# A change to a kernel

A Trainium2 kernel in raw Bass. Each change is traced through the code before it is run; then its result is given, and at the end why.

## The inputs

From the reference program:

~~~python
kernel_name = 'mk_decoder_preln_d2_seqx_r8_2d64e8'
~~~

The reference program's inputs, by name, type and shape:

~~~text
x: float32 [32, 64, 128]
ctx_512: float32 [32, 64, 64]
itok_BxS2xS_0_7: int32 [32, 64, 64]
L0_attn_wq: float32 [128, 128]
L0_attn_bq: float32 [128]
L0_attn_wk: float32 [128, 128]
L0_attn_bk: float32 [128]
L0_attn_wv: float32 [128, 128]
L0_attn_bv: float32 [128]
L0_attn_wo: float32 [128, 128]
L0_attn_bo: float32 [128]
L0_xattn_Wq: float32 [128, 1024]
L0_xattn_Wk: float32 [64, 1024]
L0_xattn_Wv: float32 [64, 1024]
L0_xattn_Wo: float32 [1024, 128]
L0_xattn_bo: float32 [128]
L0_ffn_W1: float32 [128, 32]
L0_ffn_b1: float32 [32]
L0_ffn_W2: float32 [32, 8]
L0_ffn_b2: float32 [8]
L0_ffn_Wa: float32 [8, 128, 512]
L0_ffn_Wb: float32 [8, 512, 128]
L1_attn_Wq: float32 [128, 128]
L1_attn_Wk: float32 [128, 128]
L1_attn_Wv: float32 [128, 128]
L1_attn_Wo: float32 [128, 128]
L1_attn_norm_w: float32 [16]
L1_xattn_proj_in: float32 [8, 256, 128]
L1_xattn_proj_out: float32 [8, 128, 256]
L1_ffn_Wr: float32 [128, 16]
L1_ffn_br: float32 [16]
L1_ffn_W1: float32 [16, 128, 512]
L1_ffn_W3: float32 [16, 128, 512]
L1_ffn_W2: float32 [16, 512, 128]
L1_ffn_gamma: float32 [16, 128]
L1_ffn_beta: float32 [16, 128]
~~~

## The kernel

This version passes the check below. Parts that the changes do not touch are left out, as marked.

~~~python
from contextlib import ExitStack
import numpy as np
import concourse.bass as bass
from concourse import mybir
from concourse.alu_op_type import AluOpType as ALU
ACT = mybir.ActivationFunctionType
AX = mybir.AxisListType
F32 = mybir.dt.float32
I32 = mybir.dt.int32
U32 = mybir.dt.uint32
F32R = mybir.dt.float32r
B, S, D = 32, 64, 128
P = 128
T = B * S // P
EPS = 1e-5
H0, DH0 = 16, 8
HX, DX = 16, 64
CD = 64
JX = HX * CD // P
# ... lines 20 to 24 left out
CAP = T * P
SPARE_ROW = E1 * CAP
IDLE = K1 * B * S
CONST_WIDTHS = [P, P + H0, H1, P, P, E1, SLOTS, E1, K1 * T, 1]
G = 4
GROUPS = T // G
WHOLE = -(-((GROUPS - 1) * G * P * K1 - E1 * (P - 1)) // P)
PIECE = 2
ANSWERS = 4
PIECES = T // PIECE
# ... lines 35 to 41 stand in the diff
        self.sem, self.unit, self.n = sem, unit, 0
    def on(self, instruction):
        instruction.then_inc(self.sem, self.unit)
        self.n += self.unit
        return self.n
class NormSemaphores:
    def __init__(self, sem, name):
        self.moments, self.root, self.normed = sem(f"{name}_moments"), sem(f"{name}_root"), sem(f"{name}_normed")
        self.turned, self.moved = sem(f"{name}_turned"), sem(f"{name}_moved")
class Norm:
    def __init__(self, sems, base, buffers, turn, h_of, hT_of, rounds=False):
        self.h, self.stat, self.mv, self.ve, self.rstd = buffers
        self.turn, self.h_of, self.hT_of, self.rounds = turn, h_of, hT_of, rounds
        self.moments, self.root = sems.moments, sems.root
        self.normed, self.turned, self.moved, self.base = sems.normed, sems.turned, sems.moved, base
def build(nc, a, out):
# ... lines 58 to 61 left out
    with ctx:
        def sem(name):
            return ctx.enter_context(nc.semaphore(name))
        def sb(name, shape, dt=F32, at=None):
            return (at or ctx).enter_context(nc.sbuf_tensor(name, shape, dt))
        def twice(name, shape, dt=F32, at=None):
            return [sb(f"{name}{u}", shape, dt, at) for u in range(2)]
        def row(src, parts=P):
            return src.rearrange("(o n) -> o n", o=1).to_broadcast([parts, src.shape[0]])
        PE, DVE, ACTE, POOL, SP = nc.tensor, nc.vector, nc.scalar, nc.gpsimd, nc.sync
        banks = ctx.enter_context(nc.psum_tensor("banks", [P, 8, 512], F32))
        bank = [banks[:, k, :] for k in range(8)]
        X = sb("X", [P, T, D])
        HT2 = sb("HT2", [P, 2, T * P])
        HT, HT_low = (HT2[:, k, :].rearrange("p (t n) -> p t n", t=T) for k in range(2))
        consts = sb("consts", [P, a["consts"].shape[1]])
        cut = iter(np.cumsum([0] + CONST_WIDTHS).tolist())
        ident, same_head0, head_of1, causal, before, ids, slot_start, first_rows, places_of, idle_place = (
            consts[:, c:c + w] for c, w in zip(cut, CONST_WIDTHS))
        neghalf = sb("neghalf", [P, H1])
        hT = twice("hT", [P, P])
        o_tok, oT = twice("o_tok", [P, D]), twice("oT", [P, P])
        norm_sets = [tuple(twice(f"{name}_{k}_", [P, w]) for name, w in (("h", D), ("stat", 6), ("mv", 2), ("ve", 1), ("rstd", 1)))
# ... lines 85 to 87 left out
        narrow_mem = sb("narrow_mem", [P, 2 * E0 * F0])
        wza = narrow_mem[:, 0:E0 * F0].rearrange("p (e f) -> p e f", e=E0)
        wzb = narrow_mem[:, E0 * F0:].rearrange("p (e c d) -> p e c d", e=E0, d=D)
        w2e = narrow_mem[:].rearrange("p (e d) -> p e d", d=D)
        wpi, wpo = sb("wpi", [P, EX, FX]), sb("wpo", [P, EX, CX, D])
        rw1, rw2, rb1, rb2 = sb("rw1", [P, R0]), sb("rw2", [R0, E0]), sb("rb1", [R0, 1]), sb("rb2", [B, E0])
        wqk1, wv1, wo1, nw1 = sb("wqk1", [P, 2, D]), sb("wv1", [P, D]), sb("wo1", [P, 2, D]), sb("nw1", [P, 1])
        wr, br = sb("wr", [P, E1]), sb("br", [P, E1])
        chosen, weight = sb("chosen", [P, T, S], I32), sb("weight", [P, T, CD])
        picked, gate = sb("picked", [P, G, S]), sb("gate", [P, T, EX])
        ghid = twice("ghid", [P, C0, G * P])
        wz = ExitStack()
        wza_high, wza_low = sb("wza_high", [P, E0 * F0], at=wz), sb("wza_low", [P, E0 * F0], at=wz)
# ... lines 101 to 107 stand in the diff
        w1a = ExitStack()
        wqT, wkT, wvT = (sb(n, [P, JX, P], at=w1a) for n in ("wqT", "wkT", "wvT"))
# ... lines 110 to 118 stand in the diff
        w3 = ExitStack()
        rh, zl, one = sb("rh", [R0, B], at=w3), sb("zl", [B, E0], at=w3), sb("one", [B, 1], at=w3)
        best, share0 = sb("best", [B, 8], at=w3), sb("share0", [B, K0, S], at=w3)
        best_at, best_atf, zone_start = sb("best_at", [B, 8], U32, at=w3), sb("best_atf", [B, 8], at=w3), sb("zone_start", [B, 8], at=w3)
        hots0, both0 = sb("hots0", [B, K0, E0], at=w3), sb("both0", [B, E0], at=w3)
        size0_i = sb("size0_i", [B, E0], I32, at=w3)
        size0, end0, ones0 = sb("size0", [B, E0], at=w3), sb("end0", [B, E0], at=w3), sb("ones0", [B, B], at=w3)
        half_at, halves, row_start = sb("half_at", [B, K0], at=w3), sb("halves", [B, 7, E1], at=w3), sb("row_start", [B, 1], at=w3)
        in_half = sb("in_half", [B, K0, 7 * E1], at=w3)
        zslot_row, zslot_zone = sb("zslot_row", [1, ZHALVES], U32, at=w3), sb("zslot_zone", [1, ZSLOTS], U32, at=w3)
        zslot_w = sb("zslot_w", [P, ZSLOTS], at=w3)
        zx = twice("zx", [P, 2, P], at=w3)
        zhid, zhidT = twice("zhid", [P, F0], at=w3), twice("zhidT", [P, C0, P], at=w3)
        zy, YT = twice("zy", [P, D], at=w3), sb("YT", [P, B * S], at=w3)
# ... lines 133 to 136 left out
        rows = twice("rows", [P, G, K1, D + 1])
# ... lines 138 to 141 left out
        best8, best8_at, best8_f = sb("best8", [P, T, 8]), sb("best8_at", [P, G, 8], U32), sb("best8_f", [P, K1, G])
        row_at = sb("row_at", [P, K1, G], U32)
        place = sb("place", [P, G, E1])
        shares = sb("shares", [P, K1, T])
# ... lines 146 to 154 left out
        kT, qT = twice("kT", [P, P], at=w4), twice("qT", [P, P], at=w4)
        v1 = [sb(f"v1_{u}", [P, H1, 2 * D1], at=w4) for u in range(3)]
# ... lines 157 to 164 left out
        rt1 = [m[:] for m in twice("rt1_", [P, H1], at=w4)]
# ... lines 166 to 170 left out
        xg, yn = twice("xg", [P, D + 1], at=w6), [sb(f"yn{u}", [P, D], at=w6) for u in range(ANSWERS)]
        places, answer_at = sb("places", [P, SLOTS], at=w6), [sb(f"answer_at{u}", [P, 1], U32, at=w6) for u in range(ANSWERS)]
        aside, gb = twice("aside", [P, 1], at=w6), twice("gb", [P, 2 * D], at=w6)
# ... lines 174 to 176 left out
        got = w13[:].rearrange("p k f -> p (k f)")[:, 0:T * K1 * D].rearrange("p (t k d) -> p t k d", k=K1, d=D)
        pe_end, dve_end, act_end, pool_end = sem("pe_end"), sem("dve_end"), sem("act_end"), sem("pool_end")
        first_ld, cx_ld, r_ld = Tally(sem("first_loaded"), 16), Tally(sem("cross_weights_loaded"), 16), Tally(sem("router_loaded"), 16)
        a_ld, t_ld = Tally(sem("causal_weights_loaded"), 16), Tally(sem("router1_loaded"), 16)
        zones_ld, ens_ld = Tally(sem("zone_weights_loaded"), 16), Tally(sem("ensemble_weights_loaded"), 16)
# ... lines 182 to 184 left out
        filled = Tally(sem("filled"))
        folded, fold_moved_v, fold_moved_a = sem("folded"), sem("fold_moved_by_vector"), sem("fold_moved_by_scalar")
        stream_norms, store_norms = NormSemaphores(sem, "stream_norm"), NormSemaphores(sem, "store_norm")
        n0 = Norm(stream_norms, 0, norm_sets[0], bank[0][:, 0:P], lambda n: norm_sets[0][0][n % 2][:], lambda n: hT[n % 2][:])
        n0_added = sem("n0_added")
# ... lines 190 to 197 stand in the diff
        summed, shared, p_turned, p_moved = (sem(n) for n in ("summed", "shared", "p_turned", "p_moved"))
        mixed, mix_moved, projectedx, streamedx = (sem(n) for n in ("mixed", "mix_moved", "projectedx", "streamedx"))
        wza_rounded, wza_lowered = sem("wza_rounded"), sem("wza_lowered")
        z_step, z_raised, z_hid, z_logits = Tally(sem("zone_step")), sem("zone_raised"), sem("zone_hid"), sem("zone_logits")
        z_tanh, pad_made, z_ranked, z_listed = sem("zone_tanh"), sem("pad_made"), sem("zone_ranked"), sem("zone_slots_listed")
# ... lines 203 to 206 left out
        n1 = Norm(stream_norms, 2 * T, norm_sets[0], bank[3][:, 3 * P:4 * P], lambda n: norm_sets[0][0][n % 2][:], lambda n: hT[n % 2][:])
        ne = Norm(store_norms, T, norm_sets[1], bank[7][:, 0:P], lambda n: norm_sets[1][0][n % 2][:], lambda n: HT[:, n, :], rounds=True)
# ... lines 209 to 218 left out
        r_rooted, r_turned, r_moved = sem("r_rooted"), sem("r_turned"), sem("r_moved")
# ... lines 220 to 228 left out
        def run(step, n, count=T):
            if 0 <= n < count:
                step(n)
# ... lines 232 to 236 left out
        def norm_moments(z, n):
            if n > 1:
                DVE.wait_ge(z.normed, z.base + n - 1)
                DVE.wait_ge(z.moments, 3 * (z.base + n - 1))
            DVE.bn_stats(z.stat[n % 2][:], X[:, n, :]).then_inc(z.moments, 1)
        def norm_gather(z, n):
            DVE.wait_ge(z.moments, 3 * (z.base + n) + 1)
            if n > 1:
                DVE.wait_ge(z.normed, z.base + n - 1)
            DVE.bn_aggr(z.mv[n % 2][:], z.stat[n % 2][:]).then_inc(z.moments, 1)
        def norm_invert(z, n):
            DVE.wait_ge(z.moments, 3 * (z.base + n) + 2)
            if n > 1:
                DVE.wait_ge(z.root, z.base + n - 1)
            DVE.tensor_scalar(z.ve[n % 2][:], z.mv[n % 2][:, 1:2], EPS, None, ALU.add).then_inc(z.moments, 1)
        def norm_root(z, n):
            POOL.wait_ge(z.moments, 3 * (z.base + n + 1))
            if n > 1:
                POOL.wait_ge(z.normed, z.base + n - 1)
            POOL.tensor_tensor(z.rstd[n % 2][:], z.ve[n % 2][:], neghalf[:, 0:1], ALU.pow).then_inc(z.root, 1)
        def norm_apply(z, n):
            DVE.wait_ge(z.root, z.base + n + 1)
            DVE.wait_ge(z.moments, 3 * (z.base + n + 1))
            if n > 1:
                DVE.wait_ge(z.turned, z.base + n - 1)
            DVE.tensor_scalar(z.h_of(n), X[:, n, :], z.mv[n % 2][:, 0:1], z.rstd[n % 2][:, 0:1],
                              ALU.subtract, ALU.mult).then_inc(z.normed, 1)
        def norm_turn(z, n):
            PE.wait_ge(z.normed, z.base + n + 1)
            if n > 0:
                PE.wait_ge(z.moved, z.base + n)
            PE.transpose(z.turn, z.h_of(n), ident).then_inc(z.turned, 1)
        def norm_move(z, n):
# ... lines 270 to 276 stand in the diff
            first_ld.on(SP.dma_start(wq0[:], a["L0_attn_wq"]))
            first_ld.on(SP.dma_start(wkv0[:, 0:D], a["L0_attn_wk"]))
            first_ld.on(SP.dma_start(wkv0[:, D:2 * D], a["L0_attn_wv"]))
        def scalar_first():
            first_ld.on(ACTE.dma_start(wo0[:], a["L0_attn_wo"]))
            first_ld.on(ACTE.dma_start(bq0[:], a["L0_attn_bq"].rearrange("(n o) -> n o", o=1)))
            first_ld.on(ACTE.dma_start(bkv0[:, 0:D], row(a["L0_attn_bk"])))
            first_ld.on(ACTE.dma_start(bkv0[:, D:2 * D], row(a["L0_attn_bv"])))
            first_ld.on(ACTE.dma_start(bo0[:], row(a["L0_attn_bo"])))
# ... lines 286 to 292 stand in the diff
        def sync_weights():
            cx_ld.on(SP.dma_start(wqT[:], a["L0_xattn_WqT"].rearrange("(j p) n -> p j n", p=P)))
# ... lines 295 to 304 stand in the diff
            r_ld.on(SP.dma_start(rb2[:], row(a["L0_ffn_b2"], B)))
            a_ld.on(SP.dma_start(wqk1[:, 0, :], a["L1_attn_WqT"]))
            a_ld.on(SP.dma_start(wqk1[:, 1, :], a["L1_attn_WkT"]))
            a_ld.on(SP.dma_start(wv1[:], a["L1_attn_WvT"]))
# ... lines 309 to 317 left out
            zones_ld.on(SP.dma_start(wza, a["L0_ffn_Wa"].rearrange("e d f -> d e f")))
            zones_ld.on(SP.dma_start(wzb.rearrange("p e c d -> p (e c) d"), a["L0_ffn_Wb"].rearrange("e (c p) d -> p (e c) d", p=P)))
            ens_ld.on(SP.dma_start(wpi[:], a["proj_inT"]))
            ens_ld.on(SP.dma_start(wpo[:].rearrange("p e c i -> p (e c) i"), a["proj_outT"].rearrange("e (c p) i -> p (e c) i", p=P)))
        def lin_project(n):
            u = n % 2
            PE.wait_ge(n0.moved, n0.base + n + 1)
# ... lines 325 to 327 left out
            PE.matmul(bank[1][:, 0:P], wq0[:], hT[u][:], start=True, stop=True).then_inc(q_made, 1)
            PE.matmul(bank[2][:, 0:2 * D], hT[u][:], wkv0[:], start=True, stop=True).then_inc(kv_made, 1)
        def lin_sums(n):
# ... lines 331 to 335 left out
            for b in range(2):
                rows_b = slice(b * S, b * S + S)
                PE.matmul((bank[3], bank[7])[b][:, 0:D + H0], kf[u][rows_b, :], kvb[u][rows_b, D:], start=True, stop=True).then_inc(sums_made, 1)
# ... lines 339 to 356 left out
        def tensor_linear():
            PE.wait_ge(filled.sem, filled.n)
            PE.wait_ge(first_ld.sem, first_ld.n)
            for m in range(T + 7):
# ... lines 361 to 407 left out
        def lin_stream(n):
            DVE.wait_ge(projected0, n + 1)
            DVE.wait_ge(n0_added, n + 1)
            DVE.tensor_tensor(X[:, n, :], X[:, n, :], bank[6][:, 0:P], ALU.add).then_inc(streamed0, 1)
# ... lines 412 to 415 left out
        def vector_linear():
            DVE.wait_ge(filled.sem, filled.n)
            DVE.wait_ge(first_ld.sem, first_ld.n)
            for m in range(T + 7):
                run(lin_norm_apply, m - 1)
                run(lambda n: norm_moments(n0, n), m)
                run(lin_mask, m - 4)
                run(lambda n: norm_gather(n0, n), m)
                run(lin_guard, m - 5)
                run(lambda n: norm_invert(n0, n), m)
# ... lines 426 to 431 left out
        def lin_norm_move(n):
            if n > 1:
                ACTE.wait_ge(kv_made, n - 1)
            norm_move(n0, n)
        def lin_turn_move(n):
# ... lines 437 to 439 left out
            ACTE.activation(oT[n % 2][:], bank[5][:, 0:P], ACT.Copy).then_inc(o_moved0, 1)
        def lin_exps(n):
# ... lines 442 to 445 left out
            ACTE.activation(q_exps[u][:], bank[1][:, 0:P], ACT.Exp, bias=bq0[:, 0:1]).then_inc(parts_made, 1)
            ACTE.activation(q_pos[u][:], bank[1][:, 0:P], ACT.Relu, bias=bq0[:, 0:1]).then_inc(parts_made, 1)
            ACTE.wait_ge(biased, n + 1)
            ACTE.activation(k_exps[u][:], kvb[u][:, 0:D], ACT.Exp).then_inc(parts_made, 1)
            ACTE.activation(k_pos[u][:], kvb[u][:, 0:D], ACT.Relu).then_inc(parts_made, 1)
        def scalar_linear():
            ACTE.wait_ge(filled.sem, filled.n)
            ACTE.wait_ge(first_ld.sem, first_ld.n)
            ACTE.preload_act_table(ACT.Exp)
            for m in range(T + 7):
# ... lines 456 to 459 left out
        def lin_add(n):
            POOL.wait_ge(n0.normed, n0.base + n + 1)
            POOL.tensor_tensor(X[:, n, :], X[:, n, :], bo0[:], ALU.add).then_inc(n0_added, 1)
        def pool_linear():
            POOL.wait_ge(filled.sem, filled.n)
            POOL.wait_ge(first_ld.sem, first_ld.n)
            for m in range(T + 7):
                run(lin_add, m - 1)
                run(lambda n: norm_root(n0, n), m)
            POOL.drain().then_inc(pool_end, 1)
# ... lines 470 to 500 stand in the diff
        def cross_score(n):
            u = n % 2
            PE.wait_ge(q_moved, 2 * n + 2)
# ... lines 504 to 520 stand in the diff
                m.then_inc(p_turned, 1)
        def cross_mix(n):
            u = n % 2
# ... lines 524 to 567 stand in the diff
                                  ALU.subtract).then_inc(shifted, 1)
# ... lines 569 to 575 stand in the diff
                DVE.tensor_reduce(tot[u][:, heads], pr[u][:, heads, :], AX.X, ALU.add).then_inc(summed, 1)
                DVE.wait_ge(summed, 4 * n + 2 * k + 1)
                DVE.reciprocal(tot[u][:, heads], tot[u][:, heads]).then_inc(summed, 1)
# ... lines 579 to 585 stand in the diff
            norm_apply(nx, n)
        def zone_norm_apply(n):
# ... lines 588 to 660 stand in the diff
            POOL.tensor_tensor(X[:, n, :], X[:, n, :], box[:], ALU.add).then_inc(nx_added, 1)
        def zone_add(n):
            POOL.wait_ge(nz.normed, nz.base + n + 1)
            POOL.tensor_tensor(X[:, n, :], X[:, n, :], norm_sets[1][0][n % 2][:], ALU.add).then_inc(nz_added, 1)
# ... lines 665 to 671 stand in the diff
        def zone_remainder(n):
            part = slice(n * ZONE_PART, (n + 1) * ZONE_PART)
            POOL.wait_ge(wza_rounded, n + 1)
# ... lines 675 to 709 stand in the diff
        def zone_numbers(engine, kind, table, first, count, last):
            _, values = nc.values_load_multi_w_load_instructions(
                table[0:1, first:first + count], [kind], min_val=0, max_val=last,
                skip_runtime_bounds_check_because="the tables are kept within these bounds where they are made")
            return values
        def zone_widen(n, zone):
            x, x_low = (zx[n % 2][:, k, :].bitcast(F32R) for k in range(2))
            w, w_low = (m[:, bass.ds(zone, F0)].bitcast(F32R) for m in (wza_high, wza_low))
# ... lines 718 to 730 left out
        def zone_narrow(n, zone):
# ... lines 732 to 734 left out
            for c in range(C0):
                m = PE.matmul(bank[4 + n % 2][:, 0:D], zhidT[n % 2][:, c, :], narrow_mem[:, bass.ds(zone + (E0 * F0 + c * D), D)],
# ... lines 737 to 761 left out
        def tensor_zones():
# ... lines 763 to 765 left out
            PE.wait_ge(zones_ld.sem, zones_ld.n)
# ... lines 767 to 786 left out
        def zone_move(n):
# ... lines 788 to 790 left out
            ACTE.activation(zhidT[n % 2][:], bank[2 + n % 2][:].rearrange("p (c n) -> p c n", c=C0), ACT.Copy).then_inc(z_moved, 1)
        def zone_weigh(n):
# ... lines 793 to 795 left out
            ACTE.activation(zy[n % 2][:], bank[4 + n % 2][:, 0:D], ACT.Copy, scale=zslot_w[:, n:n + 1]).then_inc(z_weighed, 1)
        def scalar_zones():
# ... lines 798 to 800 left out
            ACTE.activation(rh[:], bank[6][0:R0, 0:B], ACT.Tanh, bias=rb1[:, 0:1], scale=1.0 / S).then_inc(z_tanh, 1)
            ACTE.wait_ge(z_step.sem, z_at["shifted"])
            ACTE.activation(best[:, 0:K0], best[:, 0:K0], ACT.Exp).then_inc(z_raised, 1)
# ... lines 804 to 811 left out
        def vector_zone_routes():
            z = z_step
            first3 = slice(0, K0)
            DVE.wait_ge(filled.sem, filled.n)
# ... lines 816 to 834 left out
            z.on(DVE.tensor_reduce(both0[:], hots0[:].rearrange("b k e -> b e k"), AX.X, ALU.add))
            z_at["counted"] = z.n
            z.on(DVE.tensor_scalar(best[:, first3], best[:, first3], one[:, 0:1], None, ALU.subtract))
            z_at["shifted"] = z.n
# ... lines 839 to 854 left out
            z.on(DVE.tensor_reduce(half_at[:], hots0[:], AX.X, ALU.add))
            DVE.wait_ge(z_raised, 1)
            z.on(DVE.tensor_reduce(one[:], best[:, first3], AX.X, ALU.add))
# ... lines 858 to 870 left out
        def zone_add_up(n, rows_at):
            DVE.wait_ge(z_y_turned, n + 1)
            for g in range(2):
                if n > 0 or g > 0:
                    DVE.wait_ge(z_added, 2 * n + g)
                there = bass.ds(rows_at[g], S)
                DVE.tensor_tensor(YT[:, there], YT[:, there], bank[6 + n % 2][:, g * S:(g + 1) * S], ALU.add).then_inc(z_added, 1)
        def gate_make(g, e, n):
            tiles = slice(g * G, (g + 1) * G)
# ... lines 880 to 884 left out
            DVE.tensor_reduce(gate[:, tiles, e:e + 1], picked[:], AX.X, ALU.add).then_inc(gate_step, 1)
        def vector_zones():
# ... lines 887 to 889 left out
            DVE.wait_ge(filled.sem, filled.n)
# ... lines 891 to 898 left out
            for g in range(GROUPS):
                tiles = slice(g * G, (g + 1) * G)
                DVE.wait_ge(z_back, g + 1)
                DVE.tensor_tensor(X[:, tiles, :], X[:, tiles, :], bank[g][:].rearrange("p (t d) -> p t d", t=G), ALU.add).then_inc(z_streamed, 1)
# ... lines 903 to 909 left out
        def pool_zones():
            ends(POOL, 3)
            filled.on(POOL.memset(pad_row[:], 0.0))
            filled.on(POOL.memset(YT[:], 0.0))
# ... lines 914 to 936 left out
        ENS_FROM = 2 * G + ENS_LAG - 1
# ... lines 938 to 941 left out
        def chunk(b):
            return slice(b * S, (b + 1) * S)
# ... lines 944 to 955 left out
        def through(tick):
            return max(0, min(T, (tick - ENS_LAG + 1) // 2))
# ... lines 958 to 961 left out
        def causal_project(n):
            u = n % 2
            PE.wait_ge(n1.moved, n1.base + n + 1)
            PE.matmul(bank[3][:, 0:P], wqk1[:, 0, :], hT[u][:], start=True, stop=True)
            PE.matmul(bank[3][:, P:2 * P], wqk1[:, 1, :], hT[u][:], start=True, stop=True)
            PE.matmul(bank[3][:, 2 * P:3 * P], hT[u][:], wv1[:], start=True, stop=True).then_inc(qkv_made, 1)
# ... lines 968 to 1004 left out
        def causal_out(n):
            PE.wait_ge(divided1, n + 1)
            PE.wait_ge(rooted1, min(n + 2, T))
            for r in range(2):
                m = PE.matmul(out1, on1[n % 2][:, r].rearrange("p b i -> p (b i)"), wo1[:, r, :], start=(r == 0), stop=(r == 1))
            m.then_inc(projected1, 1)
# ... lines 1011 to 1017 stand in the diff
                    PE.wait_ge(r_step.sem, r_at[g - 1, "chosen"])
                elif g > 1:
                    PE.wait_ge(r_step.sem, r_at[g - 2, "placed"])
            if n > 0:
                PE.wait_ge(ne_lowered, n)
            norm_turn(ne, n)
        def ens_widen(g, e, n):
            if e == 0:
                PE.wait_ge(ne.moved, ne.base + G * (g + 1))
                PE.wait_ge(ne_lowered, G * (g + 1))
            if n == 0:
                PE.wait_ge(wpi_lowered, T)
            for c in range(CX):
                if n > 0:
                    PE.wait_ge(e_raised, CX * (n - 1) + c + 1)
                f, tiles = slice(c * P, (c + 1) * P), slice(g * G, (g + 1) * G)
                PE.matmul(ups[:, c, :], wpi_high[:, e, f].bitcast(F32R), HT[:, tiles, :].bitcast(F32R), start=True, stop=False)
                PE.matmul(ups[:, c, :], wpi_low[:, e, f].bitcast(F32R), HT[:, tiles, :].bitcast(F32R), start=False, stop=False)
# ... lines 1036 to 1045 left out
        def route_turn(g, half, tick):
            if g > 0:
                PE.wait_ge(r_scored, g)
            if g < 2:
# ... lines 1050 to 1052 left out
                if half:
                    PE.wait_ge(r_moved, 2 * g + half)
            else:
                PE.wait_ge(streamed1, T)
            for t in (2 * half, 2 * half + 1) if g < 2 else range(G):
# ... lines 1058 to 1060 left out
        def route_score(g, tick):
            PE.wait_ge(ne_lowered, through(tick))
            PE.wait_ge(r_moved, moves_of[g] + (2 if g < 2 else 1))
# ... lines 1064 to 1073 left out
        def tensor_layer():
            ends(PE, 4)
            PE.wait_ge(a_ld.sem, a_ld.n)
            PE.wait_ge(filled.sem, filled.n)
# ... lines 1078 to 1082 left out
            for k in range(TICKS):
# ... lines 1084 to 1100 left out
                tile_at(k, ENS_LAG, ens_turn)
# ... lines 1102 to 1105 left out
        def ens_moments(n):
            DVE.wait_ge(streamed1, n + 1)
            norm_moments(ne, n)
            norm_gather(ne, n)
            norm_invert(ne, n)
        def causal_moments(n):
            norm_moments(n1, n)
            norm_gather(n1, n)
            norm_invert(n1, n)
# ... lines 1115 to 1130 left out
        def causal_stream(n):
            DVE.wait_ge(projected1, n + 1)
            DVE.tensor_tensor(X[:, n, :], X[:, n, :], out1, ALU.add).then_inc(streamed1, 1)
        def ens_lower(n):
            DVE.wait_ge(ne.moved, ne.base + n + 1)
            DVE.tensor_tensor(HT_low[:, n, :].bitcast(F32R), ne.turn, HT[:, n, :], ALU.subtract).then_inc(ne_lowered, 1)
        def ens_stream(g, e, n):
# ... lines 1138 to 1141 left out
            for j in range(G):
                t = g * G + j
                DVE.scalar_tensor_tensor(out=X[:, t, :], in0=narrows[:, j * P:(j + 1) * P], scalar=gate[:, t, e:e + 1], in1=X[:, t, :],
                                         op0=ALU.mult, op1=ALU.add).then_inc(e_streamed, 1)
        def route_begin(g):
# ... lines 1147 to 1150 left out
            for t in range(G):
                z.on(DVE.bn_stats(stat4[:, t, :], X[:, g * G + t, :]))
# ... lines 1153 to 1158 left out
        def route_apply(g):
# ... lines 1160 to 1164 left out
            for t in range(G):
                z.on(DVE.tensor_scalar(rows[g % 2][:, t, 0, 0:D], X[:, g * G + t, :], mv4[:, t, 0:1], rstd4[:, t:t + 1],
# ... lines 1167 to 1191 left out
        def route_place(g):
# ... lines 1193 to 1199 left out
            for k in range(K1):
                DVE.wait_ge(z.sem, z.n - K1 + 1)
                z.on(DVE.tensor_reduce(rk[:, k, :], hots[k][:], AX.X, ALU.add))
# ... lines 1203 to 1208 left out
        def vector_slots(first, count):
# ... lines 1210 to 1233 left out
            z.on(DVE.tensor_reduce(slot_ef[:, 0:count], past, AX.X, ALU.add))
# ... lines 1235 to 1239 left out
            z.on(DVE.tensor_reduce(slot_ef[:, 0:count], past, AX.X, ALU.add))
# ... lines 1241 to 1257 left out
        def vector_layer():
# ... lines 1259 to 1262 left out
            DVE.wait_ge(filled.sem, filled.n)
# ... lines 1264 to 1299 left out
        def causal_project_move(n):
# ... lines 1301 to 1305 left out
            ACTE.activation(qT[u][:], bank[3][:, 0:P], ACT.Copy).then_inc(qkv_moved, 1)
            ACTE.activation(kT[u][:], bank[3][:, P:2 * P], ACT.Copy).then_inc(qkv_moved, 1)
            if n > 2:
                ACTE.wait_ge(mixed1, n - 2)
            ACTE.activation(v1[n % 3][:, :, 0:D1], bank[3][:, 2 * P:3 * P].rearrange("p (h d) -> p h d", h=H1), ACT.Copy).then_inc(qkv_moved, 1)
        def causal_square(n):
# ... lines 1312 to 1315 left out
            ACTE.activation(o1[n % 2].rearrange("p r b i -> p b r i"), mixes1.rearrange("p b (r i) -> p b r i", r=2), ACT.Copy).then_inc(taken1, 1)
# ... lines 1317 to 1321 left out
        def causal_root(n):
# ... lines 1323 to 1325 left out
            ACTE.activation(rt1[n % 2], sums1, ACT.Sqrt, scale=EPS, bias=eps_col).then_inc(rooted1, 1)
        wpi_f, wpi_hf, wpi_lf = (w[:].rearrange("p e f -> p (e f)") for w in (wpi, wpi_high, wpi_low))
        def ens_round(n):
            part = slice(n * ENS_PART, (n + 1) * ENS_PART)
            ACTE.activation(wpi_hf[:, part].bitcast(F32R), wpi_f[:, part], ACT.Copy).then_inc(wpi_rounded, 1)
# ... lines 1331 to 1336 left out
        def route_move(g, half=0):
            ACTE.wait_ge(r_turned, moves_of[g] + half + 1)
# ... lines 1339 to 1342 left out
            ACTE.activation(hT4[:, tiles, :], turned.rearrange("p (t n) -> p t n", n=P), ACT.Copy).then_inc(r_moved, 1)
        def route_copy(g):
# ... lines 1345 to 1347 left out
            ACTE.activation(rows[g % 2][:, :, 1, 0:D], rows[g % 2][:, :, 0, 0:D], ACT.Copy).then_inc(r_copied, 1)
        def scalar_layer():
# ... lines 1350 to 1352 left out
            ACTE.wait_ge(filled.sem, filled.n)
# ... lines 1354 to 1379 left out
        def ens_remainder(n):
            part = slice(n * ENS_PART, (n + 1) * ENS_PART)
            POOL.wait_ge(wpi_rounded, n + 1)
            POOL.tensor_tensor(wpi_lf[:, part].bitcast(F32R), wpi_f[:, part], wpi_hf[:, part], ALU.subtract).then_inc(wpi_lowered, 1)
# ... lines 1384 to 1446 left out
        def slot_widen(n, e):
# ... lines 1448 to 1451 left out
            PE.matmul(bank[2 * u][:], hT[u][:], w13[:, 0, bass.ds(e, F1)], start=True, stop=True).then_inc(gate_up, 1)
            PE.matmul(bank[2 * u + 1][:], hT[u][:], w13[:, 1, bass.ds(e, F1)], start=True, stop=True).then_inc(value_up, 1)
# ... lines 1454 to 1488 left out
        def slot_x_move(n):
# ... lines 1490 to 1492 left out
            ACTE.activation(hT[n % 2][:], bank[2 * (n % 2)][:, 0:P], ACT.Copy).then_inc(x_moved, 1)
# ... lines 1494 to 1500 left out
        def slot_hidden_move(n):
# ... lines 1502 to 1504 left out
            ACTE.activation(prodT[n % 2], bank[4][:].rearrange("p (c n) -> p c n", c=C1), ACT.Copy).then_inc(h_moved, 1)
# ... lines 1506 to 1634 left out
        def scalar_answers():
            ACTE.wait_ge(r_step.sem, r_at["apart"])
            ACTE.activation(shares[:, 1, :], shares[:, 1, :], ACT.Exp).then_inc(r_raised, 1)
# ... lines 1638 to 1709 left out
~~~

## The check

Each version is built for the chip and then run in the instruction-level simulator with its race detector on. The run must end, and the outputs must be finite and agree with the reference within bounds. A version can fail by a data race, a semaphore race, a deadlock, NaN or inf, wrong values, a read of memory that it has not written, or a refusal by the build. The simulator fills memory that was never written with NaN and refuses most reads of bytes that still belong to an earlier tile.

## Change 1, to the kernel above

~~~diff
--- before.py
+++ after.py
@@ -35,7 +35,7 @@
 ZSLOTS = (K0 * B + E0) // 2
 ZHALVES = 2 * ZSLOTS
 C0, CX, C1 = F0 // P, FX // P, F1 // P
-ZONE_LAG, ENS_LAG = 5, 9
+ENS_LAG = 9
 ZONE_PART, ENS_PART = E0 * F0 // T, EX * FX // T
 class Tally:
     def __init__(self, sem, unit=1):
@@ -101,7 +101,7 @@
         w1 = ExitStack()
         wq0, wkv0, wo0 = sb("wq0", [P, D], at=w1), sb("wkv0", [P, 2 * D], at=w1), sb("wo0", [P, D], at=w1)
         bq0, bkv0, bo0 = sb("bq0", [P, 1], at=w1), sb("bkv0", [P, 2 * D], at=w1), sb("bo0", [P, D], at=w1)
-        wqk, wvo, box = sb("wqk", [P, JX, P], at=w1), sb("wvo", [P, JX, D], at=w1), sb("box", [P, D], at=w1)
+        wqk, wvo, box = sb("wqk", [P, JX, P], at=w1), sb("wvo", [P, 2, JX, D], at=w1), sb("box", [P, D], at=w1)
         q_exps, q_pos, qf, k_exps, k_pos, kf = (twice(n, [P, P], at=w1) for n in ("q_exps", "q_pos", "qf", "k_exps", "k_pos", "kf"))
         kvb, kvsum = twice("kvb", [P, 2 * D + H0], at=w1), twice("kvsum", [P, 2, D + H0], at=w1)
         den = twice("den", [P, H0], at=w1)
@@ -110,9 +110,10 @@
         wox = sb("wox", [P, JX, D], at=w1a)
         w1a.close()
         w2 = ExitStack()
-        qx, prT, ov = (twice(n, [P, JX, P], at=w2) for n in ("qx", "prT", "ov"))
+        qx, prT = (twice(n, [P, JX, P], at=w2) for n in ("qx", "prT"))
+        ov = twice("ov", [P, 2, JX, S], at=w2)
         pr = twice("pr", [P, HX, S], at=w2)
-        ctxT, ctxd = twice("ctxT", [P, 2, P], at=w2), twice("ctxd", [P, 2, P], at=w2)
+        ctxT, ctxd = twice("ctxT", [P, 2, S], at=w2), twice("ctxd", [P, 2, CD], at=w2)
         top, tot = twice("top", [P, HX], at=w2), twice("tot", [P, HX], at=w2)
         w2.close()
         w1.close()
@@ -190,8 +191,8 @@
         q_made, kv_made, parts_made, biased = (sem(n) for n in ("q_made", "kv_made", "map_parts_made", "kv_biased"))
         mapped, sums_made, sums_masked, applied, divided0 = (sem(n) for n in ("mapped", "sums_made", "sums_masked", "applied", "divided0"))
         o_turned0, o_moved0, projected0, streamed0 = (sem(n) for n in ("o_turned0", "o_moved0", "projected0", "streamed0"))
-        nx = Norm(stream_norms, T, norm_sets[0], bank[6][:, 0:P], lambda n: norm_sets[0][0][n % 2][:], lambda n: hT[n % 2][:])
-        nz = Norm(store_norms, 0, norm_sets[1], bank[6][:, P:2 * P], lambda n: norm_sets[1][0][n % 2][:], lambda n: HT[:, n, :], rounds=True)
+        nx = Norm(stream_norms, T, norm_sets[0], bank[0][:, 0:P], lambda n: norm_sets[0][0][n % 2][:], lambda n: hT[n % 2][:])
+        nz = Norm(store_norms, 0, norm_sets[1], bank[1][:, 0:P], lambda n: norm_sets[1][0][n % 2][:], lambda n: HT[:, n, :], rounds=True)
         nx_added, nz_added, nz_lowered, nz_pooled = sem("nx_added"), sem("nz_added"), sem("nz_lowered"), sem("nz_pooled")
         keys_in, vals_in = [sem(f"keys_in{u}") for u in range(2)], [sem(f"vals_in{u}") for u in range(2)]
         queried, q_moved, scored, shifted, raised = (sem(n) for n in ("queried", "q_moved", "scored", "shifted", "raised"))
@@ -270,7 +271,7 @@
             ACTE.wait_ge(z.turned, z.base + n + 1)
             dst = z.hT_of(n)
             ACTE.activation(dst.bitcast(F32R) if z.rounds else dst, z.turn, ACT.Copy).then_inc(z.moved, 1)
-        zeroed = 4
+        zeroed = 3
         def sync_first():
             first_ld.on(SP.dma_start(X[:], a["x"].rearrange("b s d -> (b s) d").rearrange("(t p) d -> p t d", p=P)))
             first_ld.on(SP.dma_start(consts[:], a["consts"]))
@@ -286,7 +287,6 @@
         def pool_first():
             filled.on(POOL.memset(neghalf[:], -0.5))
             filled.on(POOL.memset(wkT[:], 0.0))
-            filled.on(POOL.memset(wvT[:], 0.0))
             filled.on(POOL.memset(wo1[:], 0.0))
             for u in range(2):
                 filled.on(POOL.memset(kvb[u][:, 2 * D:], 1.0))
@@ -295,10 +295,11 @@
             cx_ld.on(SP.dma_start(wox[:], a["L0_xattn_Wo"].rearrange("(j p) n -> p j n", p=P)))
             cx_ld.on(SP.dma_start(box[:], row(a["L0_xattn_bo"])))
             SP.wait_ge(filled.sem, zeroed)
-            for w, name in ((wkT, "L0_xattn_WkT"), (wvT, "L0_xattn_WvT")):
-                src = a[name].rearrange("(j g p) n -> g p j n", g=2, p=DX)
-                for g in range(2):
-                    cx_ld.on(SP.dma_start(w[g * DX:(g + 1) * DX, :, g * CD:(g + 1) * CD], src[g]))
+            keys, values = (a[name].rearrange("(j g p) n -> g p j n", g=2, p=DX) for name in ("L0_xattn_WkT", "L0_xattn_WvT"))
+            for g in range(2):
+                cx_ld.on(SP.dma_start(wkT[g * DX:(g + 1) * DX, :, g * CD:(g + 1) * CD], keys[g]))
+                for copy in range(2):
+                    cx_ld.on(SP.dma_start(wvT[g * DX:(g + 1) * DX, :, copy * CD:(copy + 1) * CD], values[g]))
             r_ld.on(SP.dma_start(rw1[:], a["L0_ffn_W1"]))
             r_ld.on(SP.dma_start(rw2[:], a["L0_ffn_W2"]))
             r_ld.on(SP.dma_start(rb1[:], a["L0_ffn_b1"].rearrange("(n o) -> n o", o=1)))
@@ -470,31 +471,51 @@
         def tensor_fold():
             ends(PE, 1)
             PE.wait_ge(cx_ld.sem, cx_ld.n)
-            for j in range(JX):
-                quarter = slice((j % 4) * P, (j % 4 + 1) * P)
-                PE.matmul(bank[j // 4][:, quarter], wqT[:, j, :], wkT[:, j, :], start=True, stop=True)
-                PE.matmul(bank[2 + j // 4][:, quarter], wvT[:, j, :], wox[:, j, :], start=True, stop=True).then_inc(folded, 1)
+            for k in range(2):
+                for j in range(4 * k, 4 * k + 4):
+                    m = PE.matmul(bank[k][:, j % 4 * P:(j % 4 + 1) * P], wqT[:, j, :], wkT[:, j, :], start=True, stop=True)
+                m.then_inc(folded, 1)
+            for k in range(2):
+                for j in range(4 * k, 4 * k + 4):
+                    for g in range(2):
+                        half = slice(g * DX, (g + 1) * DX)
+                        m = PE.matmul(bank[2 + 2 * g + k][:, j % 4 * P:(j % 4 + 1) * P], wvT[half, j, :], wox[half, j, :], start=True, stop=True)
+                m.then_inc(folded, 1)
             PE.drain().then_inc(pe_end, 1)
         def vector_fold():
             ends(DVE, 1)
-            DVE.wait_ge(folded, JX)
+            cross_moments(0)
             for k in range(2):
+                DVE.wait_ge(folded, k + 1)
                 DVE.tensor_copy(wqk[:, 4 * k:4 * k + 4, :], bank[k][:].rearrange("p (j n) -> p j n", j=4)).then_inc(fold_moved_v, 1)
+            DVE.wait_ge(folded, 4)
+            DVE.tensor_copy(wvo[:, 1, 4:8, :], bank[5][:].rearrange("p (j n) -> p j n", j=4)).then_inc(fold_moved_v, 1)
             DVE.drain().then_inc(dve_end, 1)
         def scalar_fold():
             ends(ACTE, 1)
-            ACTE.wait_ge(folded, JX)
-            for k in range(2):
-                ACTE.activation(wvo[:, 4 * k:4 * k + 4, :], bank[2 + k][:].rearrange("p (j n) -> p j n", j=4), ACT.Copy).then_inc(fold_moved_a, 1)
+            for g, k in ((0, 0), (1, 0), (0, 1)):
+                ACTE.wait_ge(folded, 3 + k)
+                ACTE.activation(wvo[:, g, 4 * k:4 * k + 4, :], bank[2 + 2 * g + k][:].rearrange("p (j n) -> p j n", j=4),
+                                ACT.Copy).then_inc(fold_moved_a, 1)
             ACTE.drain().then_inc(act_end, 1)
         def pool_fold():
             ends(POOL, 1)
+            norm_root(nx, 0)
             POOL.drain().then_inc(pool_end, 1)
+        out_sums = [bank[7][:, 0:D], bank[6][:, 0:D]]
+        QUERY, SCORE, MIX, OUT, ZTURN = 1, 2, 3, 4, 5
+        def half_of(b, g):
+            k = (b + g) % 2
+            return slice(k * S, (k + 1) * S)
         def cross_query(n):
-            PE.wait_ge(nx.moved, nx.base + n + 1)
-            if n > 0:
-                PE.wait_ge(q_moved, 2 * n)
             for k in range(2):
+                if k == 0:
+                    PE.wait_ge(nx.moved, nx.base + n + 1)
+                elif n >= ZTURN - QUERY:
+                    PE.wait_ge(nz_lowered, n + QUERY - ZTURN + 1)
+                    PE.wait_ge(nz_pooled, n + QUERY - ZTURN + 1)
+                if n > 0:
+                    PE.wait_ge(q_moved, 2 * n - 1 + k)
                 for j in range(4):
                     m = PE.matmul(bank[k][:, j * P:(j + 1) * P], wqk[:, 4 * k + j, :], hT[n % 2][:], start=True, stop=True)
                 m.then_inc(queried, 1)
@@ -504,17 +525,18 @@
             PE.wait_ge(keys_in[u], (n // 2 + 1) * 32)
             if n > 0:
                 PE.wait_ge(shifted, 4 * n)
+            for j in range(JX):
+                for b in range(2):
+                    for g in range(2):
+                        rows_b, half = slice(b * S, (b + 1) * S), slice(g * CD, (g + 1) * CD)
+                        m = PE.matmul(bank[2 + g][rows_b, j * S:(j + 1) * S], qx[u][half, j, rows_b], ctxT[u][half, b, :],
+                                      start=True, stop=True)
+            m.then_inc(scored, 1)
+        def cross_turn(n):
+            PE.wait_ge(shared, 2 * n + 2)
+            if n > 0:
+                PE.wait_ge(mix_moved, 2 * n)
             for k in range(2):
-                for j in range(4):
-                    for b in range(2):
-                        m = PE.matmul(bank[2 + k][b * S:(b + 1) * S, j * P:(j + 1) * P],
-                                      qx[u][:, 4 * k + j, b * S:(b + 1) * S], ctxT[u][:, b, :], start=True, stop=True)
-                m.then_inc(scored, 1)
-        def cross_turn(n):
-            for k in range(2):
-                PE.wait_ge(shared, 2 * n + k + 1)
-                if n > 0:
-                    PE.wait_ge(mix_moved, 2 * n)
                 for j in range(4 * k, 4 * k + 4):
                     m = PE.transpose(bank[4 + k][:, (j % 4) * P:(j % 4 + 1) * P],
                                      pr[n % 2][:, 2 * j:2 * j + 2, :].rearrange("p h m -> p (h m)"), ident)
@@ -524,44 +546,50 @@
             PE.wait_ge(p_moved, 2 * n + 2)
             PE.wait_ge(vals_in[u], (n // 2 + 1) * 32)
             for b in range(2):
-                PE.matmul(bank[4 + b][:], ctxd[u][:, b, :], prT[u][:, :, b * S:(b + 1) * S], start=True, stop=True).then_inc(mixed, 1)
+                for g in range(2):
+                    half, there = slice(g * S, (g + 1) * S), half_of(b, g)
+                    m = PE.matmul(bank[4 + g][there, :], ctxd[u][half, b, :], prT[u][half, :, b * S:(b + 1) * S], start=True, stop=True)
+            m.then_inc(mixed, 1)
         def cross_out(n):
             PE.wait_ge(mix_moved, 2 * n + 2)
             if n > 0:
-                PE.wait_ge(streamedx, n)
+                PE.wait_ge(streamedx, 2 * n)
             for j in range(JX):
-                m = PE.matmul(bank[7][:, 0:D], ov[n % 2][:, j, :], wvo[:, j, :], start=(j == 0), stop=(j == JX - 1))
+                for b in range(2):
+                    for g in range(2):
+                        half = half_of(b, g)
+                        m = PE.matmul(out_sums[(b + g) % 2][b * S:(b + 1) * S, :], ov[n % 2][half, g, j, :], wvo[half, g, j, :],
+                                      start=(j == 0), stop=(j == JX - 1))
             m.then_inc(projectedx, 1)
         def cross_norm_turn(n):
-            if n >= ZONE_LAG:
-                PE.wait_ge(nz_lowered, n - ZONE_LAG + 1)
-                PE.wait_ge(nz_pooled, n - ZONE_LAG + 1)
+            if n > 0:
+                PE.wait_ge(q_moved, 2 * n - 1)
             norm_turn(nx, n)
         def zone_norm_turn(n):
-            PE.wait_ge(nx.moved, nx.base + min(n + ZONE_LAG, T))
+            PE.wait_ge(q_moved, 2 * min(n + ZTURN - QUERY, T))
             if n > 0:
                 PE.wait_ge(nz_lowered, n)
                 PE.wait_ge(nz_pooled, n)
             norm_turn(nz, n)
         def tensor_cross():
             ends(PE, 2)
-            for m in range(T + ZONE_LAG):
-                run(cross_turn, m - 3)
-                run(cross_norm_turn, m - 1)
-                run(zone_norm_turn, m - ZONE_LAG)
-                run(cross_score, m - 2)
-                run(cross_mix, m - 3)
-                run(cross_query, m - 1)
-                run(cross_out, m - 3)
+            for m in range(T + ZTURN):
+                run(cross_score, m - SCORE)
+                run(cross_out, m - OUT)
+                run(cross_norm_turn, m - QUERY)
+                run(zone_norm_turn, m - ZTURN)
+                run(cross_turn, m - MIX)
+                run(cross_query, m - QUERY)
+                run(cross_mix, m - MIX)
             PE.drain().then_inc(pe_end, 1)
         def cross_shift(n):
             u = n % 2
+            DVE.wait_ge(scored, n + 1)
+            if n > 1:
+                DVE.wait_ge(p_turned, 2 * n - 2)
             for k in range(2):
-                heads = slice(8 * k, 8 * k + 8)
+                heads = slice(k, HX, 2)
                 s = bank[2 + k][:].rearrange("p (h m) -> p h m", h=8)
-                DVE.wait_ge(scored, 2 * n + k + 1)
-                if n > 1:
-                    DVE.wait_ge(p_turned, 2 * n - 2)
                 DVE.tensor_reduce(top[u][:, heads], s, AX.X, ALU.max).then_inc(shifted, 1)
                 DVE.wait_ge(shifted, 4 * n + 2 * k + 1)
                 DVE.tensor_tensor(pr[u][:, heads, :], s, top[u][:, heads].unsqueeze(2).to_broadcast([P, 8, S]),
@@ -569,7 +597,7 @@
         def cross_share(n):
             u = n % 2
             for k in range(2):
-                heads = slice(8 * k, 8 * k + 8)
+                heads = slice(k, HX, 2)
                 DVE.wait_ge(raised, 2 * n + k + 1)
                 if n > 1:
                     DVE.wait_ge(shared, 2 * n - 2)
@@ -579,7 +607,13 @@
         def cross_stream(n):
             DVE.wait_ge(projectedx, n + 1)
             DVE.wait_ge(nx_added, n + 1)
-            DVE.tensor_tensor(X[:, n, :], X[:, n, :], bank[7][:, 0:D], ALU.add).then_inc(streamedx, 1)
+            DVE.tensor_tensor(X[:, n, :], X[:, n, :], out_sums[0], ALU.add).then_inc(streamedx, 1)
+            DVE.wait_ge(streamedx, 2 * n + 1)
+            DVE.tensor_tensor(X[:, n, :], X[:, n, :], out_sums[1], ALU.add).then_inc(streamedx, 1)
+        def cross_moments(n):
+            norm_moments(nx, n)
+            norm_gather(nx, n)
+            norm_invert(nx, n)
         def cross_norm_apply(n):
             if n > 1:
                 DVE.wait_ge(nx_added, n - 1)
@@ -588,73 +622,70 @@
             if n > 1:
                 DVE.wait_ge(nz_added, n - 1)
             norm_apply(nz, n)
-        def zone_norm_moments(n):
-            DVE.wait_ge(streamedx, n + 1)
+        def zone_moments(n):
+            DVE.wait_ge(streamedx, 2 * n + 2)
             norm_moments(nz, n)
+            norm_gather(nz, n)
+            norm_invert(nz, n)
         def zone_lower(n):
             DVE.wait_ge(nz.moved, nz.base + n + 1)
             DVE.tensor_tensor(HT_low[:, n, :].bitcast(F32R), nz.turn, HT[:, n, :], ALU.subtract).then_inc(nz_lowered, 1)
             DVE.tensor_reduce(pooled[:, 2 * n:2 * n + 2], nz.turn.rearrange("p (b n) -> p b n", b=2), AX.X, ALU.add).then_inc(nz_pooled, 1)
-        def zone_round(n):
-            part = slice(n * ZONE_PART, (n + 1) * ZONE_PART)
-            DVE.tensor_copy(wza_high[:, part].bitcast(F32R), narrow_mem[:, part]).then_inc(wza_rounded, 1)
         def vector_cross():
             ends(DVE, 2)
-            DVE.wait_ge(zones_ld.sem, zones_ld.n)
-            for m in range(T + ZONE_LAG):
-                run(cross_norm_apply, m - 1)
-                run(zone_norm_apply, m - ZONE_LAG)
-                run(lambda n: norm_moments(nx, n), m)
-                run(zone_norm_moments, m - 4)
-                run(lambda n: norm_gather(nx, n), m)
-                run(lambda n: norm_gather(nz, n), m - 4)
-                run(lambda n: norm_invert(nx, n), m)
-                run(lambda n: norm_invert(nz, n), m - 4)
-                run(cross_shift, m - 2)
-                run(cross_share, m - 2)
-                run(zone_lower, m - ZONE_LAG)
-                run(zone_round, m)
-                run(cross_stream, m - 3)
+            for m in range(T + ZTURN):
+                run(cross_shift, m - SCORE)
+                run(zone_lower, m - ZTURN)
+                run(cross_stream, m - OUT)
+                run(zone_moments, m - OUT)
+                run(cross_share, m - SCORE)
+                run(zone_norm_apply, m - OUT)
+                run(cross_norm_apply, m)
+                run(cross_moments, m + 1)
             DVE.drain().then_inc(dve_end, 1)
         def cross_norm_move(n):
             if n > 1:
                 ACTE.wait_ge(queried, 2 * n - 2)
             norm_move(nx, n)
-        def cross_raise(n):
-            for k in range(2):
-                heads = slice(8 * k, 8 * k + 8)
-                ACTE.wait_ge(shifted, 4 * n + 2 * k + 2)
-                ACTE.activation(pr[n % 2][:, heads, :], pr[n % 2][:, heads, :], ACT.Exp, scale=DX ** -0.5).then_inc(raised, 1)
+        def cross_raise(n, k):
+            heads = slice(k, HX, 2)
+            ACTE.wait_ge(shifted, 4 * n + 2 * k + 2)
+            ACTE.activation(pr[n % 2][:, heads, :], pr[n % 2][:, heads, :], ACT.Exp, scale=DX ** -0.5).then_inc(raised, 1)
         def cross_turn_move(n):
             for k in range(2):
                 ACTE.wait_ge(p_turned, 2 * n + k + 1)
                 if n > 1:
-                    ACTE.wait_ge(mixed, 2 * n - 2)
+                    ACTE.wait_ge(mixed, n - 1)
                 ACTE.activation(prT[n % 2][:, 4 * k:4 * k + 4, :], bank[4 + k][:].rearrange("p (j n) -> p j n", j=4),
                                 ACT.Copy).then_inc(p_moved, 1)
         def cross_mix_move(n):
-            for b in range(2):
-                ACTE.wait_ge(mixed, 2 * n + b + 1)
-                if n > 1:
-                    ACTE.wait_ge(projectedx, n - 1)
-                ACTE.activation(ov[n % 2][:, :, b * S:(b + 1) * S], bank[4 + b][:].rearrange("p (j n) -> p j n", j=JX),
-                                ACT.Copy).then_inc(mix_moved, 1)
+            ACTE.wait_ge(mixed, n + 1)
+            if n > 1:
+                ACTE.wait_ge(projectedx, n - 1)
+            for g in range(2):
+                ACTE.activation(ov[n % 2][:, g, :, :], bank[4 + g][:].rearrange("p (j n) -> p j n", j=JX), ACT.Copy).then_inc(mix_moved, 1)
         def cross_query_move(n):
             for k in range(2):
                 ACTE.wait_ge(queried, 2 * n + k + 1)
                 if n > 1:
-                    ACTE.wait_ge(scored, 2 * n - 2)
+                    ACTE.wait_ge(scored, n - 1)
                 ACTE.activation(qx[n % 2][:, 4 * k:4 * k + 4, :], bank[k][:].rearrange("p (j n) -> p j n", j=4),
                                 ACT.Copy).then_inc(q_moved, 1)
+        def zone_round(n):
+            part = slice(n * ZONE_PART, (n + 1) * ZONE_PART)
+            ACTE.activation(wza_high[:, part].bitcast(F32R), narrow_mem[:, part], ACT.Copy).then_inc(wza_rounded, 1)
         def scalar_cross():
             ends(ACTE, 2)
-            for m in range(T + ZONE_LAG):
-                run(cross_turn_move, m - 3)
-                run(cross_norm_move, m - 1)
-                run(lambda n: norm_move(nz, n), m - ZONE_LAG)
-                run(cross_raise, m - 2)
-                run(cross_mix_move, m - 3)
-                run(cross_query_move, m - 1)
+            ACTE.wait_ge(zones_ld.sem, zones_ld.n)
+            for m in range(T + ZTURN):
+                run(lambda n: cross_raise(n, 0), m - SCORE)
+                run(cross_norm_move, m - QUERY)
+                run(lambda n: norm_move(nz, n), m - ZTURN)
+                run(lambda n: cross_raise(n, 1), m - SCORE)
+                run(cross_turn_move, m - MIX)
+                run(cross_query_move, m - QUERY)
+                run(cross_mix_move, m - MIX)
+                run(zone_round, m)
             ACTE.drain().then_inc(act_end, 1)
         def cross_add(n):
             POOL.wait_ge(nx.normed, nx.base + n + 1)
@@ -665,7 +696,7 @@
         def cross_weigh(n):
             u = n % 2
             for k in range(2):
-                heads = slice(8 * k, 8 * k + 8)
+                heads = slice(k, HX, 2)
                 POOL.wait_ge(summed, 4 * n + 2 * k + 2)
                 POOL.tensor_tensor(pr[u][:, heads, :], pr[u][:, heads, :],
                                    tot[u][:, heads].unsqueeze(2).to_broadcast([P, 8, S]), ALU.mult).then_inc(shared, 1)
@@ -675,35 +706,30 @@
             POOL.tensor_tensor(wza_low[:, part].bitcast(F32R), narrow_mem[:, part], wza_high[:, part], ALU.subtract).then_inc(wza_lowered, 1)
         def pool_cross():
             ends(POOL, 2)
-            for u in range(2):
-                filled.on(POOL.memset(ctxT[u][:], 0.0))
-                filled.on(POOL.memset(ctxd[u][:], 0.0))
-            POOL.wait_ge(zones_ld.sem, zones_ld.n)
-            for m in range(T + ZONE_LAG):
-                run(cross_add, m - 1)
-                run(zone_add, m - ZONE_LAG)
-                run(lambda n: norm_root(nx, n), m)
-                run(lambda n: norm_root(nz, n), m - 4)
-                run(cross_weigh, m - 2)
-                run(zone_remainder, m)
+            for m in range(T + ZTURN):
+                run(lambda n: norm_root(nz, n), m - OUT)
+                run(cross_weigh, m - SCORE)
+                run(zone_add, m - OUT)
+                run(cross_add, m)
+                run(zone_remainder, m - 1)
+                run(lambda n: norm_root(nx, n), m + 1)
             POOL.drain().then_inc(pool_end, 1)
         def keys_load(n):
             u = n % 2
             if n > 1:
-                SP.wait_ge(scored, 2 * n - 2)
+                SP.wait_ge(scored, n - 1)
             for g in range(2):
                 d = slice(g * S, (g + 1) * S)
-                SP.dma_start(ctxT[u][d, :, d], a["ctxT"][2 * n:2 * n + 2].rearrange("b c m -> c b m")).then_inc(keys_in[u], 16)
+                SP.dma_start(ctxT[u][d, :, :], a["ctxT"][2 * n:2 * n + 2].rearrange("b c m -> c b m")).then_inc(keys_in[u], 16)
         def values_load(n):
             u = n % 2
             if n > 1:
-                SP.wait_ge(mixed, 2 * n - 2)
+                SP.wait_ge(mixed, n - 1)
             for g in range(2):
                 d = slice(g * S, (g + 1) * S)
-                SP.dma_start(ctxd[u][d, :, d], a["ctx_512"][2 * n:2 * n + 2].rearrange("b m c -> m b c")).then_inc(vals_in[u], 16)
+                SP.dma_start(ctxd[u][d, :, :], a["ctx_512"][2 * n:2 * n + 2].rearrange("b m c -> m b c")).then_inc(vals_in[u], 16)
         def sync_cross():
             ends(SP, 2)
-            SP.wait_ge(filled.sem, filled.n)
             for m in range(T + 2):
                 run(keys_load, m)
                 run(values_load, m - 2)
@@ -1011,7 +1037,9 @@
         def ens_turn(n):
             g, e = divmod(2 * n + ENS_LAG - ENS_FROM, EX)
             if g > 0:
-                PE.wait_ge(r_moved, 2 * (g - 1) + (e > 2) + (e >= 3))
+                moves = 2 * (g - 1) + (2 if e > 2 else 0)
+                if moves:
+                    PE.wait_ge(r_moved, moves)
                 if e > 6:
                     PE.wait_ge(r_step.sem, r_at[g - 1, "placed"])
                 elif e > 4:
~~~

### Trace

1. The diff, in order.
- Constants: `ZONE_LAG` goes, `ENS_LAG = 9` stays.
- Buffers: `wvo` becomes [P, 2, JX, D]; `ov` becomes [P, 2, JX, S]; `ctxT`, `ctxd` shrink to two dense blocks.
- Norm turns: nx to bank 0, nz to bank 1.
- `zeroed` 4 to 3, memset of `wvT` gone; `wvT` loaded twice along columns.
- Fold: `wvo` built per half g in banks 2 to 5; nx tile 0 statistics started in the fold.
- Cross: score, mix and out become 64x64 tiles; out uses banks 7 and 6; `scored`, `mixed` count 1 per tile, `streamedx` 2; heads are `slice(k, HX, 2)`; stages are reordered.
- `zone_round` moves to ScalarE; the ctx memsets and SP's `filled` wait go.
- `ens_turn` skips a wait for zero.

2. Are all bytes of `wvT` written? For g=0,1 and copy=0,1 the DMA fills partitions g*64..+64, columns copy*64..+64: the whole 128x128 of each j. `wkT` is still block diagonal and needs its memset. `filled` now counts neghalf 1, wkT 2, wo1 3, so `zeroed = 3` covers the memset of wkT. The memset is gone with the need for it.

3. Fold arithmetic. `wvT[half, j, :]` is 64 rows by 128 columns, with c repeated, so the result is the head 2j+g product on both partition halves. Row half 0 writes banks 2, 3 and row half 1 writes banks 4, 5. In the fold two row tiles never share a bank, and the Trainium skill's PSUM page says that different row tiles cannot access the same bank at the same time. `folded`: keys 1, 2; values 3 (banks 2, 4), 4 (banks 3, 5). ScalarE waits 3, 3, 4 for banks 2, 4, 3; VectorE waits 1, 2, 4 for banks 0, 1, 5. All four blocks of `wvo` are written, each once. Only single matmuls use the quarters, so a later `start` clears bits but no data.

4. Fold start of nx. `cross_moments(0)` takes moments from 48: waits 49, 50, then 51 at VectorE's end. `norm_root(nx, 0)` waits 3*(16+0+1)=51 and raises root to 17. `cross_norm_apply(0)` waits 17. X[:,0] is settled after the linear phase. In the cross loop `cross_moments(m + 1)` covers 1 to 15, so the total is 96, the base that n1 expects (2T tiles).

5. Score layout. qx partitions are (g, c) for head 2j+g. `bank[2 + g][rows_b, j*S..]` gets that head, so bank 2+k holds heads k, k+2, ..., matching `slice(k, HX, 2)`: 8 heads x 64 = 512 columns. Lhs and rhs share the same half. Transposes take `2*j:2*j+2`, both parities, hence the wait `shared, 2 * n + 2`. Values agree.

6. Mix and out. prT partition is g*64+m. Mix reads half g and writes bank 4+g at half (b+g)%2. Out reads `ov[half, g, j]` and `wvo[half, g, j]` at that half and writes `out_sums[(b+g)%2]` rows b. Pairs: (0,0) and (1,1) use row half 0, bank 7; (0,1) and (1,0) use row half 1, bank 6. Each bank has one row half. Could a `start` clear another sum? b=0 covers quadrants 0, 1 and b=1 covers 2, 3; the zero region is bank x written quadrants, so each j=0 clears only its own. VectorE adds both sums, waiting `2 * n + 1` between.

7. One increment on the last of several tiled matmuls: does it cover the earlier ones? The tensor engine page of the Trainium skill says that matmuls of different tiles still complete in program order, so `scored`, `mixed` and `projectedx` are sound.

8. Banks 0 and 1 by hand, m=8. nx turn 7 waits q_moved 13, the first move of query 6, then writes bank 0. Query 7 k=0 waits nx.moved for tile 7. nz turn 3 waits q_moved 2*7=14, both moves of query 6, then writes bank 1. Query 7 k=1 waits nz_lowered and nz_pooled 7+1-5+1=4, tile 3 finished; `zone_lower` itself waits nz.moved, so ScalarE has also read. Last: m=20, tile 15 waits min(19,16)*2=32, the final value. First: m=5, tile 0 waits 8, four queries. No conflict on either bank.

9. Banks 2 to 7. Score n waits shifted 4n; VectorE reads after scored n+1. Turn n waits mix_moved 2n, mix n waits p_moved 2n+2, mix moves wait mixed n+1. Out n waits streamedx 2n, both adds of tile n-1. All are released before the next write.

10. Buffers at distance two. qx: scored n-1; ctxT: scored n-1; prT and ctxd: mixed n-1; ov: projectedx n-1; pr: p_turned 2n-2; hT: queried 2n-2. Each equals the count through tile n-2. Does VectorE's work on odd heads of `pr` clash with ScalarE's `Exp` on even heads? The 64-element rows interleave but share no byte; each parity is passed by shifted 4n+2k+2, raised 2n+k+1, summed 4n+2k+2.

11. Can order deadlock? At m: PE score(m-2), out(m-4), both turns and `cross_turn` need results from step m-1. VectorE shift then needs score; ScalarE raise 0 needs shift, then its moves need the turns; PE query k=0 needs the nx move and k=1 needs `zone_lower`, second on VectorE. ScalarE raise 1 precedes share; turn_move precedes PE mix. VectorE's `zone_norm_apply` needs root nz(m-4), first on GpSimd and fed by `zone_moments` earlier on VectorE. `cross_norm_apply(m)` needs the root issued at m-1. `cross_add(m)` comes after on GpSimd. SP values n follow keys n+2, which need score n at PE step n+2; mix n is at n+3. No cycle closes.

12. X order: add waits normed; stream waits nx_added n+1; nz statistics wait streamedx 2n+2; `zone_add` waits nz.normed. `zone_remainder` on GpSimd lost its zones_ld wait, but wza_rounded n+1 comes from ScalarE, which waited zones_ld in full. ScalarE Copy into F32R has the same form as `ens_round`.

13. ctxT and ctxd: both 64-partition halves are DMA-filled completely; `keys_in` and `vals_in` wait 32 per use. The removed memset has no reader. SP still starts after `ends(SP, 2)`, past the old w1a readers.

14. Space: `wvo` adds 4 KiB, ctxT and ctxd save 2 KiB, `ov` is unchanged. Growth is 2 KiB in w1+w2; the total cannot be formed. `ens_turn`: for e of 3 or more both forms give 2(g-1)+2; only a wait for 0 vanishes.

15. Forecast: no fault found. The riskiest new access is the split output in banks 6 and 7, closed by the (b+g)%2 pairing of row half with bank and by `streamedx, 2 * n`. Residual risks are the unseen space total and omitted lines. A pass is expected.

Verdict before the run: it passes the check (chance of passing: 83 in 100).

### Result

The version passed the check. It also gave the right result on a Trainium2 chip.

## Why change 1 passed

A near version failed with a data race:

~~~text
RaceCondition: Single-core race (core 0)
WRITE(wo1) without proper synchronization with prior op WRITE(wo1) which is Pool instruction #7, but this WRITE is only synchronized with Pool instructions through #6. The current op is SDMA packets on HWDGE queue of SP (qSPDynamicHW) engines 0,1,2,3,4,5,6,7,8,9,10,11,12,13,14,15 (#21 on engine 0).
Prior Instruction I-61 :  PL Memset out=[dt.float32@wo1_set:[[256, 128], [1, 256]]] mode=Const constant=0  update:S[filled]++1
[cut]
~~~

From that version to this one:

~~~diff
--- before.py
+++ after.py
@@ -272,5 +272,5 @@
             dst = z.hT_of(n)
             ACTE.activation(dst.bitcast(F32R) if z.rounds else dst, z.turn, ACT.Copy).then_inc(z.moved, 1)
-        zeroed = 2
+        zeroed = 3
         def sync_first():
             first_ld.on(SP.dma_start(X[:], a["x"].rearrange("b s d -> (b s) d").rearrange("(t p) d -> p t d", p=P)))
~~~

The easiest place to break is the count in `SP.wait_ge(filled.sem, zeroed)`. `pool_first` makes its memsets in order: neghalf brings `filled` to 1, `wkT` to 2 and `wo1` to 3, now that the `wvT` memset is gone. The old order had four, hence `zeroed = 4`. SP must pass this wait before it issues its later weight loads.

Two of those targets need zeroed bytes first. `wkT` is block diagonal, and `wo1` is cleared by `POOL.memset(wo1[:], 0.0)`. The DMA into `wo1` is among the left-out lines, but the message shows it on SP's queue. With `zeroed = 3` both memsets have completed before either load.

The near version had `zeroed = 2`, which still covers `wkT` but not `wo1`. Its message names exactly that pair: the Pool memset of `wo1`, instruction #7, against SDMA packets of SP that are ordered only through #6. The rule, from the message, is that two writes of the same bytes need an order. The count comes from the code.

`wvT` can drop its memset because the loads over `g` and `copy` fill all 128 partitions and all 128 columns of every j. The near version's run therefore tests only the wait count, not the tiled matmuls. Those rest on the pairing of row half with bank and on this version's own pass.

The trace in hindsight. The forecast was right. Step 2 decided it: "neghalf 1, wkT 2, wo1 3" is the right count. It tied the wait only to "the memset of wkT", for which 2 would already be enough. The load that needs the third increment is the one into `wo1`, and the trace never asked about it, so the real risk closed on a correct number with half its reason.



Step 14 left the space total open; the build has settled it. The passes in the simulator and on the chip also agree with the bank pairing of steps 3, 5 and 6 and the stage order of step 11. The `wo1` load is in left-out lines, but its memset is printed.

To carry over. When a change removes a memset that a counting semaphore numbers, recount the increments and check the new wait value against every later load whose target is memset, not only the nearest one.
